# A change to a kernel

A Trainium2 kernel in raw Bass. Each change is traced through the code before it is run; then its result is given, and at the end why.

## The inputs

The reference program's inputs, by name, type and shape:

~~~text
L0_attn_x: float32 [4, 2048, 256]
L0_attn_c_attn_w: float32 [768, 256]
L0_attn_c_attn_b: float32 [768]
L0_attn_q2l_w: float32 [32, 16]
L0_attn_q2l_b: float32 [32]
L0_attn_kv2l_w: float32 [32, 16]
L0_attn_kv2l_b: float32 [32]
L0_attn_l2o_w: float32 [16, 32]
L0_attn_l2o_b: float32 [16]
L0_attn_wqk_w: float32 [32, 32]
L0_attn_wqk_b: float32 [32]
L0_attn_cproj_w: float32 [256, 256]
L0_attn_cproj_b: float32 [256]
L0_ffn_rw1: float32 [256, 1024]
L0_ffn_rb1: float32 [1024]
L0_ffn_rw2: float32 [1024, 8]
L0_ffn_rb2: float32 [8]
L0_ffn_ew1: float32 [8, 256, 1024]
L0_ffn_eb1: float32 [8, 1024]
L0_ffn_ew2: float32 [8, 1024, 256]
L0_ffn_eb2: float32 [8, 256]
~~~

## The kernel

This version passes the check below. Parts that the changes do not touch are left out, as marked.

~~~python
from contextlib import ExitStack
import numpy as np
import concourse.bass as bass
from concourse import mybir
F32 = mybir.dt.float32
F32R = mybir.dt.float32r
BF16 = mybir.dt.bfloat16
U32 = mybir.dt.uint32
ALU = mybir.AluOpType
ACT = mybir.ActivationFunctionType
AX = mybir.AxisListType
P = 128
B, T, C = 4, 2048, 256
N = B * T
H, HD, L = 16, 16, 32
HG = P // L
G = H // HG
CH = 512
NC = T // CH
TT = CH // P
KC = C // P
# ... lines 22 to 34 left out
    def sem(self, name):
        return self.ctx.enter_context(self.nc.semaphore(f"{self.stage}_{name}"))
def project_heads(nc, a, d):
# ... lines 38 to 40 left out
    with ExitStack() as ctx:
        s = Scope(nc, ctx, "proj")
        sb, ps, sem = s.sb, s.ps, s.sem
# ... lines 44 to 82 left out
        consts_in = sem("consts_in")
        filled = sem("filled")
        folded = sem("folded")
# ... lines 86 to 110 left out
        loads = [
# ... lines 112 to 139 left out
        def _(pool):
            def load(chunk, buf):
                pool.dma_start(xt[:, buf], xt_src[chunk]).then_inc(xt_in[buf], 16)
            def low_x(c):
# ... lines 144 to 151 left out
                if more:
                    pool.wait_ge(x_split, chunks(c, 1, 1))
                    load(nxt, buf)
# ... lines 155 to 161 left out
            load(0, 0)
            load(1, 1)
# ... lines 164 to 166 left out
        def _(sp):
            for dst, src in loads:
                sp.dma_start(dst, src).then_inc(consts_in, 16)
# ... lines 170 to 192 left out
        def _(pe):
            pe.wait_ge(consts_in, 16 * len(loads))
# ... lines 195 to 199 left out
            last.then_inc(folded, 1)
            nc.tensor.matmul(fin_q[:, 0:G], fold_q[:], b_cq[:], start=True, stop=True)
            nc.tensor.matmul(fin_q[:, G:2 * G], fold_k[:], b_ck[:], start=True, stop=True)
            nc.tensor.matmul(fin_k[:, 0:P], rot[:, 0], wqk[:], start=True, stop=True).then_inc(folded, 1)
# ... lines 204 to 247 left out
        def _(act):
# ... lines 249 to 274 left out
            act.wait_ge(consts_in, 16 * len(loads))
# ... lines 276 to 281 left out
        def _(dve):
# ... lines 283 to 286 left out
            dve.wait_ge(consts_in, 16 * len(loads))
            dve.wait_ge(folded, 2)
# ... lines 289 to 292 left out
            for high, _, src in split:
                nc.vector.tensor_copy(high, src).then_inc(high_weights, 1)
            nc.vector.tensor_copy(rot_r[:], rot[:, 1]).then_inc(weights_ready, 1)
            for i, (high, low, src) in enumerate(split):
                dve.wait_ge(high_weights, i + 1)
                nc.vector.tensor_tensor(low, src, high.bitcast(F32), ALU.subtract).then_inc(weights_ready, 1)
            nc.vector.tensor_scalar(b_q[:], fin_q[:, 0:G], b_small[:, 0:1], None, ALU.add).then_inc(weights_ready, 1)
            nc.vector.tensor_scalar(b_k[:], fin_q[:, G:2 * G], b_small[:, 1:2], None, ALU.add).then_inc(weights_ready, 1)
            dve.wait_ge(filled, 3)
            dve.wait_ge(weights_ready, WEIGHTS)
            def rope(c):
# ... lines 304 to 307 left out
                for i, (x, bias, table, dst) in enumerate(outs):
# ... lines 309 to 312 left out
                    nc.vector.scalar_tensor_tensor(dst, lat[par][x][:], bias[:, g:g + 1], table[:, at],
                                                   ALU.add, ALU.mult).then_inc(roped, 1)
            def finish(c):
# ... lines 316 to 318 left out
                nc.vector.tensor_tensor(k_full[:, par], fin_k[:], k_cos[:, c[1] % OPS], ALU.add).then_inc(k_full_done, 1)
# ... lines 320 to 326 left out
            def values(c):
                buf = c[1] // G % 2
                for pair in range(2):
                    dve.wait_ge(v_ready, chunks(c, 2, pair + 1))
                    dve.wait_ge(v_out[buf], chunks(c, 16 * G, FREE, bufs=2))
                    for t in range(2):
                        last = nc.vector.tensor_tensor(
                            v_tok[:, buf, 2 * pair + t, :, 0:HD],
                            v_ps[pair][:, t, :].rearrange("p (h e) -> p h e", e=HD),
                            b_v[:].rearrange("p (h e) -> p h e", e=HD), ALU.add)
# ... lines 337 to 350 left out
KS = [(p, c, kt) for p in range(2) for c in range(NC) for kt in range(TT * (c + 1))]
KSG = len(KS) // 2
MU = [(c, j, t, kb) for c in range(NC) for j in range(HG) for t in range(TT) for kb in range(c + 1)]
MUG = len(MU)
PER_STEP = MUG // KSG
LEAD = 5 * HG * TT
CHUNK_END = [TT * (c + 1) * (c + 2) // 2 for c in range(NC)]
MU_END = [HG * TT * (c + 1) * (c + 2) // 2 for c in range(NC)]
def maxima_ending(k):
    done = LEAD + PER_STEP * (k + 1)
# ... lines 361 to 364 left out
def attend(nc, a, d):
    ITS = SLOTS // 2
    NK = len(KS)
    with ExitStack() as ctx:
        s = Scope(nc, ctx, "att")
        sb, ps, sem = s.sb, s.ps, s.sem
# ... lines 371 to 385 left out
        score_ps = [ps(f"score{i}", [P, CH]) for i in range(3)]
# ... lines 387 to 389 left out
        consts_in = sem("consts_in")
# ... lines 391 to 400 left out
        exped = sem("exped")
# ... lines 402 to 411 left out
        loads = [(mask_f[:], a["mask"]), (ident[:], a["ident"])]
# ... lines 413 to 415 left out
        def misc_uses():
            out = []
            for k in range(NK):
# ... lines 419 to 423 left out
            if maxima_ending(NK - 1) is not None:
                out.append(("max", maxima_ending(NK - 1)))
# ... lines 426 to 432 left out
        def max_bank(u):
            return (u - LEAD) % 3
        uses = misc_uses()
        assert len(uses) == MISC_BODY, uses
        def first_of_chunk(k):
            return KS[k][2] == 0
        def chunk_step(k):
            return NC * KS[k][0] + KS[k][1]
        def last_step(n):
            return (n // NC) * KSG + CHUNK_END[n % NC]
        def load(sp, slot, par, c):
            for dst, f in ((q_st[0:L, c], 0), (q_st[L:2 * L, c], 0), (q_st[2 * L:3 * L, c], 1),
                           (k_st[0:L, par, c], 2), (k_st[L:2 * L, par, c], 3), (k_st[2 * L:3 * L, par, c], 2)):
                sp.dma_start(dst.bitcast(F32), qk_src[slot, c, f]).then_inc(loaded[c], 16)
            sp.dma_start(v_st[:, par, c], d["v"][slot, c]).then_inc(loaded[c], 16)
        def put_shift(sp, m):
            for row, src in ((3 * L, max_high), (3 * L + 1, max_low)):
                sp.dma_start(q_st[row:row + 1, m % NC].rearrange("p j (t n) -> p (j t) n", n=P).bitcast(F32),
                             src[:, m % 2].bitcast(F32)).then_inc(shift_in[m % 2], 16)
        @block.sync
        def _(sp):
            for dst, src in loads:
                sp.dma_start(dst, src).then_inc(consts_in, 16)
            for c in range(NC):
                load(sp, 0, 0, c)
# ... lines 458 to 460 left out
            with sp.Fori(0, B) as b, sp.Fori(0, G // 2) as gp:
# ... lines 462 to 464 left out
                for k in range(NK + 1):
                    n = chunk_step(k - 1) if k else None
                    if k and (k == NK or first_of_chunk(k)):
                        sp.wait_ge(weighted, it * NK + k)
                        load(sp, slot[n // NC + 1], (n // NC + 1) % 2, n % NC)
                    m = maxima_ending(k - 1) if k else None
                    if m is not None:
                        sp.wait_ge(max_split, it * (2 * NC) + (m + 1 + FREE))
                        put_shift(sp, m)
                    n = 2 * NC - 1 if k == NK else sums_at(k)
                    if n is not None:
                        sp.wait_ge(y_done, it * (2 * NC) + (n + 1 + FREE))
                        sp.dma_start(d["y"][b, n % NC, :, :, bass.ds(cols[n // NC], HG * HD)],
                                     y[:, n % 2].rearrange("p t j e -> p t (j e)")).then_inc(y_out[n % 2], 16)
            for i in range(2):
                sp.wait_ge(y_out[i], 16 * ITS * NC + FREE)
            for c in range(NC):
                sp.wait_ge(loaded[c], 112 * (SLOTS + 1))
            for i in range(2):
                sp.wait_ge(shift_in[i], 32 * (ITS * NC + 1))
        @block.tensor
        def _(pe):
            def max_unit(base, u, wait_free=True):
                group, r = divmod(u, MUG)
                c, j, t, kb = MU[r]
                par = group % 2
                if r == 0 or MU[r - 1][0] != c:
                    pe.wait_ge(loaded[c], base * (2 * 112) + 112 * (group + 1))
                if wait_free:
                    pe.wait_ge(unit_reduced, base * (2 * MUG) + (u - 1 if (u - LEAD) % (2 * MUG) < 2 else u - 2))
                width = CH if kb < c else (t + 1) * P
                out = max_ps[max_bank(u)]
                last = nc.tensor.matmul(out[:, 0:width], q_st[0:3 * L, c, j, t * P:(t + 1) * P],
                                        k_st[0:3 * L, par, kb, j, 0:width], start=True, stop=(kb < c))
                if kb == c:
                    last = nc.tensor.matmul(out[:, width - P:width], ident_b[:], mask[:], start=False, stop=True)
                last.then_inc(unit_scored, 1)
            def misc_free(it, use):
                before = [what for what, _ in uses[:max(use - MISC_HEAD, 0)]]
                if use:
                    pe.wait_ge(max_split, it * (2 * NC) + ((min(use, MISC_HEAD) + before.count("max")) + FREE))
                if use >= MISC_HEAD:
                    pe.wait_ge(y_done, it * (2 * NC) + (before.count("sum") + FREE))
            def transpose_max(it, m, use):
                pe.wait_ge(max_combined, it * (2 * NC) + (m + 1))
                misc_free(it, use)
                nc.tensor.transpose(misc[0:HG * TT, 0:P], neg_max[:, m % 2], ident[:]).then_inc(misc_ready, 1)
            def turn_sums(it, n, use):
                pe.wait_ge(acc_read, it * (2 * NC) + (n + 1))
                misc_free(it, use)
                for t in range(TT):
                    last = nc.tensor.transpose(misc[:, t * P:(t + 1) * P], y_raw[:, n % 2, t * P:(t + 1) * P], ident[:])
# ... lines 517 to 532 stand in the diff
                p, c, kt = KS[k]
                diag = kt >= TT * c
                pe.wait_ge(exped, exps_through(HG * (k + 1)))
                if diag:
                    before = (NC * p + c) * TT + (kt - TT * c)
                    pe.wait_ge(masked, it * (2 * NC * TT) + (before + 1))
                if kt == 0 and k:
                    pe.wait_ge(acc_read, it * (2 * NC) + (NC * p + c))
                q0 = max(kt - TT * c, 0) * P
                for j in range(HG):
                    last = nc.tensor.matmul(acc[j * L:(j + 1) * L, q0:CH], v_st[:, p, kt // TT, kt % TT, j * L:(j + 1) * L],
                                            probs[:, k % 4, j, q0:CH], start=(kt == 0), stop=(kt == TT * (c + 1) - 1),
                                            skip_group_check=True)
                last.then_inc(weighted, 1)
            pe.wait_ge(consts_in, 16 * len(loads))
            pe.wait_ge(ones_set, 3)
            for u in range(LEAD):
                max_unit(0, u, wait_free=(u >= 2))
# ... lines 551 to 570 stand in the diff
                if maxima_ending(NK - 1) is not None:
                    transpose_max(it, maxima_ending(NK - 1), MISC_HEAD + use)
                    use += 1
                turn_sums(it, 2 * NC - 1, MISC_HEAD + use)
        @block.scalar
        def _(act):
            def read_acc(it, n):
                act.wait_ge(weighted, it * NK + last_step(n))
                act.wait_ge(y_done, it * (2 * NC) + (max(n - 1, 0) + FREE))
                nc.scalar.activation(y_raw[:, n % 2], acc[:], ACT.Copy).then_inc(acc_read, 1)
            with act.Fori(0, ITS) as it:
                for k in range(NK):
                    p, c, kt = KS[k]
                    q0 = max(kt - TT * c, 0) * P
                    if k >= 4:
                        act.wait_ge(weighted, it * NK + (k - 3))
                    for j in range(HG):
                        act.wait_ge(scored, it * (HG * NK) + (HG * k + j + 1))
                        nc.scalar.activation(probs[:, k % 4, j, q0:CH], score_ps[(HG * k + j) % 3][:, q0:CH],
                                             ACT.Exp).then_inc(exped, 1)
                    if k and first_of_chunk(k):
                        read_acc(it, chunk_step(k) - 1)
                read_acc(it, 2 * NC - 1)
        @block.gpsimd
        def _(pool):
            zero = pool.to_reg(0.0)
            with pool.Fori(0, ITS) as it:
                for k in range(NK):
                    p, c, kt = KS[k]
                    if kt < TT * c:
                        continue
                    q0 = (kt - TT * c) * P
                    pool.wait_ge(exped, it * (HG * NK) + HG * (k + 1))
                    pool.sem_inc(edge_due, 1)
                    edge = probs[:, k % 4, :, q0:q0 + P]
                    nc.gpsimd.affine_select(out=edge, in_=edge, pattern=[[0, HG], [1, P]], compare_op=ALU.is_ge,
                                            fill=zero, base=0, channel_multiplier=-1).then_inc(masked, 1)
        @block.vector
        def _(dve):
            nc.vector.memset(k_st[3 * L:3 * L + 2].bitcast(F32), 1.0).then_inc(ones_set, 1)
            dve.wait_ge(consts_in, 16 * len(loads))
            nc.vector.tensor_copy(mask[:], mask_f[:]).then_inc(ones_set, 1)
            nc.vector.tensor_copy(ident_b[:], ident[:]).then_inc(ones_set, 1)
            def reduce_unit(base, u):
                r = u % MUG
                c, j, t, kb = MU[r]
                m = NC * (u // MUG) + c
                width = CH if kb < c else (t + 1) * P
                dve.wait_ge(unit_scored, base * (2 * MUG) + (u + 1))
                nc.vector.tensor_reduce(partial_max[:, m % 2, j * TT + t, kb:kb + 1], max_ps[max_bank(u)][:, 0:width],
                                        AX.X, ALU.max).then_inc(unit_reduced, 1)
# ... lines 622 to 642 left out
            for u in range(LEAD):
# ... lines 644 to 648 left out
            with dve.Fori(0, ITS) as it:
                use = 0
                for k in range(NK):
                    for i in range(PER_STEP):
                        reduce_unit(it, LEAD + PER_STEP * k + i)
# ... lines 654 to 659 left out
                    if maxima_ending(k) is not None:
                        combine_max(it, maxima_ending(k), LEAD + PER_STEP * (k + 1))
                if maxima_ending(NK - 1) is not None:
                    split_max(it, maxima_ending(NK - 1), MISC_HEAD + use)
# ... lines 664 to 666 left out
SUBS = 2
DROPPED = 65536
def mix_and_route(nc, a, d, keep_on_chip):
# ... lines 670 to 673 left out
    with ExitStack() as ctx:
        s = Scope(nc, ctx, "mix")
        sb, ps, sem = s.sb, s.ps, s.sem
# ... lines 677 to 681 left out
        cproj_b = sb("cproj_b", [P, C])
# ... lines 683 to 685 left out
        rb1 = sb("rb1", [P, MC])
        rw2 = sb("rw2", [P, MC, L])
        rb2 = sb("rb2", [P, TT, E])
        ident = sb("ident", [P, P])
        fold8 = sb("fold8", [P, E])
        before_f = sb("before_f", [P, P])
        before = sb("before", [P, P], BF16)
        ones_b = sb("ones_b", [P, P], BF16)
        rev = sb("rev", [P, E])
        head_map = sb("head_map", [64, 64])
        bias_col = sb("bias_col", [64, P])
        ones = sb("ones", [64, P])
        w_out = sb("w_out", [P, KC, C])
        b_out = sb("b_out", [P, C])
        eps = sb("eps", [P, 1])
        zero_rows = sb("zero_rows", [P, 2048])
        yr = sb("yr", [P, SUBS, TT, C])
        yt = sb("yt", [P, KC, CH])
        xr = sb("xr", [P, SUBS, TT, C])
        xb = sb("xb", [P, SUBS, TT, C])
        z = sb("z", [P, SUBS, TT, C])
        x1 = sb("x1", [P, ROUND, TT, C])
        stats = sb("stats", [P, SUBS, TT, 6])
        moments = sb("moments", [P, SUBS, TT, 2])
        std = sb("std", [P, SUBS, TT])
        rstd = sb("rstd", [P, SUBS, TT])
        shift = sb("shift", [P, SUBS, TT])
        x1t_high = sb("x1t_high", [P, KC, CH], F32R)
        x1t_low = sb("x1t_low", [P, KC, CH], F32R)
        hid = sb("hid", [P, MC, CH])
        l2 = sb("l2", [P, CH])
        logits = sb("logits", [P, TT, E])
        rest = sb("rest", [P, TT, E])
        top = sb("top", [P, 2, TT])
        cand = sb("cand", [P, 2, TT, E])
        rank = sb("rank", [P, 2, TT])
        hot = sb("hot", [P, 2, TT, E])
        hot_b = sb("hot_b", [P, SUBS, TT, E], BF16)
        seen = sb("seen", [P, E])
        seen_add = sb("seen_add", [P, E])
        seen_b = sb("seen_b", [P, SUBS, E], BF16)
        at_pos = sb("at_pos", [P, 2, TT, E])
        pos = sb("pos", [P, 2 * TT])
        fits = sb("fits", [P, 2 * TT])
        slot = sb("slot", [P, 2 * TT])
        off = sb("off", [P, 2 * TT])
        clipped = sb("clipped", [P, 2 * TT])
        scatter_idx = sb("scatter_idx", [P, SUBS, 2 * TT], U32)
        mix_ps = [ps(f"mix{i}", [P, 2, C]) for i in range(2)]
        xt_ps = [ps(f"xt{i}", [P, CH]) for i in range(2)]
# ... lines 736 to 741 stand in the diff
        disp_zeroed = sem("disp_zeroed")
        chunk_in = [sem(f"chunk_in{i}") for i in range(SUBS)]
        biased = sem("biased")
        mixed = sem("mixed")
        z_done = sem("z_done")
        stats_done = sem("stats_done")
        moments_done = sem("moments_done")
        aggr_due = sem("aggr_due")
        std_done = sem("std_done")
        rstd_done = sem("rstd_done")
        norm_ready = sem("norm_ready")
        x1_done = sem("x1_done")
        turned = sem("turned")
        high_done = sem("high_done")
        rw1_split = sem("rw1_split")
        turned_copied = sem("turned_copied")
        x1t_split = sem("x1t_split")
        hid_ready = sem("hid_ready")
        hid_done = sem("hid_done")
        l2_ready = sem("l2_ready")
        l2_copied = sem("l2_copied")
        logits_ready = sem("logits_ready")
        step_done = sem("step_done")
        hot_done = sem("hot_done")
        pos_ready = sem("pos_ready")
        pos_read = sem("pos_read")
        slots_done = sem("slots_done")
        scatter_due = sem("scatter_due")
        scattered = [sem(f"scattered{i}") for i in range(ROUND)]
        rows_free = sem("rows_free")
        x1_out = [sem(f"x1_out{i}") for i in range(ROUND)]
        for free in (z_done, turned_copied, l2_copied, pos_read, *x1_out, hid_ready, logits_ready, x1_done,
                     hid_done, mixed, x1t_split):
            nc.sync.sem_inc(free, FREE)
        nc.sync.sem_inc(rows_free, ROUND)
        block = ctx.enter_context(nc.Block())
        loads = [
            (l2o[:], a["l2o"]), (kv2l[:], a["kv2l"]), (kv2l_b[:], a["kv2l_b"]), (l2o_b[:], a["l2o_b"]),
            (cproj[:], a["cproj_t"].rearrange("(g r) n -> r g n", r=64)), (cproj_b[:], a["cproj_b"]),
            (rw1[:], a["rw1"].rearrange("(k p) n -> p k n", p=P)), (rb1[:], a["rb1"]),
# ... lines 782 to 787 stand in the diff
        x_src = a["x"].rearrange("(i t p) c -> i p t c", p=P, t=TT)
        def after(c, k):
            return c[0], c[1] + k
        def count(c, per, plus=0, bufs=1):
            body, r = c
            return body * (ROUND // bufs * per) + (r // bufs * per + plus)
        def run_steps(engine, step):
            step((0, 0))
            with engine.Fori(0, BODIES) as it:
                for r in range(1, ROUND + 1):
                    step((it, r))
            for c in range(BODIES * ROUND + 1, NCH):
                step((0, c))
        def is_first(c):
            return isinstance(c[0], int) and c[1] == 0
        def is_last(c, ahead):
            return isinstance(c[0], int) and c[1] + ahead >= NCH
        @block.sync
        def _(sp):
            def load(chunk, buf):
                sp.dma_start(yr[:, buf], d["y"].rearrange("b c p t n -> (b c) p t n")[chunk]).then_inc(chunk_in[buf], 16)
                sp.dma_start(xr[:, buf], x_src[chunk]).then_inc(chunk_in[buf], 16)
            def store(c, chunk):
# ... lines 811 to 820 stand in the diff
            sp.wait_ge(turned, KC)
            sp.wait_ge(biased, 1)
            load(2, 0)
            store((0, 0), 0)
            def step(c):
                chunk = {k: c[0] * ROUND + (c[1] + k) for k in (1, 3)}
                if not isinstance(c[0], int):
                    chunk = {k: sp.snap(v) for k, v in chunk.items()}
                if not is_last(c, 3):
                    sp.wait_ge(turned, count(c, 2 * KC, 3 * KC))
                    sp.wait_ge(biased, count(c, 1, 2))
                    load(chunk[3], (c[1] + 3) % SUBS)
                if not is_last(c, 1):
                    store(after(c, 1), chunk[1])
                if not is_first(c):
                    done = after(c, -1)
                    sp.wait_ge(scattered[done[1] % ROUND], count(done, 16 * 2 * TT, 16 * 2 * TT, bufs=ROUND))
                    sp.sem_inc(rows_free, 1)
            run_steps(sp, step)
            for i in range(ROUND):
                sp.wait_ge(x1_out[i], 16 * NCH // ROUND + FREE)
        @block.gpsimd
        def _(pool):
            pool.memset(eps[:], EPS).then_inc(set_up, 1)
            pool.memset(ones[:], 1.0).then_inc(set_up, 1)
            pool.memset(seen[:], 0.0).then_inc(set_up, 1)
# ... lines 847 to 853 stand in the diff
                pool.wait_ge(chunk_in[sub], count(c, 32, 32, bufs=SUBS))
                if c[1] >= SUBS:
                    pool.wait_ge(z_done, count(c, 2, 2 - 2 * SUBS + FREE))
                nc.gpsimd.tensor_tensor(xb[:, sub], xr[:, sub], b_out[:].unsqueeze(1).broadcast_to([P, TT, C]),
                                        ALU.add).then_inc(biased, 1)
            def scatter(c):
                pool.wait_ge(slots_done, count(c, 1, 1))
                pool.sem_inc(scatter_due, 1)
                pool.wait_ge(disp_zeroed, 16 * E)
                for kt in range(2 * TT):
                    pool.indirect_dma_start(
                        d["disp"], bass.IndirectOffsetOnAxis(ap=scatter_idx[:, c[1] % SUBS, kt:kt + 1], axis=0),
                        x1[:, c[1] % ROUND, kt % TT, :], None, bounds_check=last_slot, oob_is_err=False,
                    ).then_inc(scattered[c[1] % ROUND], 16)
            def step(c):
                if not is_first(c):
                    scatter(after(c, -1))
                if not is_last(c, 2):
                    bias(after(c, 2))
            bias((0, 0))
            bias((0, 1))
            run_steps(pool, step)
            scatter((0, NCH - 1))
            for i in range(ROUND):
# ... lines 878 to 884 stand in the diff
            pe.wait_ge(folded, 3)
            for g in range(G):
                half = 64 * (g % 2)
                nc.tensor.matmul(mix_ps[1][half:half + 64, g // 2, :], head_map[:], cproj[:, g], start=True, stop=True)
            for g in range(G):
# ... lines 890 to 895 stand in the diff
                    for t in range(TT):
                        last = nc.tensor.transpose(xt_ps[k][:, t * P:(t + 1) * P], source(t)[:, k * P:(k + 1) * P], ident[:])
                    last.then_inc(turned, 1)
            def turn_x1(c):
                pe.wait_ge(x1_done, count(c, TT, TT + FREE))
                turn(lambda t: x1[:, c[1] % ROUND, t], lambda k: pe.wait_ge(turned_copied, count(c, KC, k + 1 + FREE)))
            def turn_y(c):
                pe.wait_ge(chunk_in[c[1] % SUBS], count(c, 32, 32, bufs=SUBS))
                turn(lambda t: yr[:, c[1] % SUBS, t], lambda k: None if is_first(c) else
                     pe.wait_ge(x1t_split, count(c, KC, k + 1 - KC + FREE)))
            def mix(c):
                pe.wait_ge(turned_copied, count(c, KC, KC + FREE))
                for i in range(2):
                    if not is_first(c):
                        pe.wait_ge(z_done, count(c, 2, i - 1 + FREE))
                    for t in range(2):
                        for k in range(KC):
                            last = nc.tensor.matmul(mix_ps[i][:, t, :], yt[:, k, (2 * i + t) * P:(2 * i + t + 1) * P],
                                                    w_out[:, k], start=(k == 0), stop=(k == KC - 1))
                    last.then_inc(mixed, 1)
            def router(c, m):
                if m == 0:
                    pe.wait_ge(x1t_split, count(c, 2, 2 + FREE))
                if not is_first(c) or m >= 2:
                    pe.wait_ge(hid_done, count(c, MC, m - 1 + FREE))
                terms = [(w, x, k) for k in range(KC) for w, x in ((rw1_high, x1t_high), (rw1_high, x1t_low), (rw1_low, x1t_high))]
                for i, (w, x, k) in enumerate(terms):
                    last = nc.tensor.matmul(hid_ps[m % 2][:], w[:, k, m * P:(m + 1) * P], x[:, k, :],
                                            start=(i == 0), stop=(i == len(terms) - 1))
                last.then_inc(hid_ready, 1)
            def router_out(c):
                pe.wait_ge(hid_done, count(c, MC, MC + FREE))
                pe.wait_ge(l2_copied, count(c, 1, FREE))
                for m in range(MC):
                    j = m % HG
                    last = nc.tensor.matmul(l2_ps[j * L:(j + 1) * L, :], rw2[:, m, :], hid[:, m, :],
                                            start=(m < HG), stop=(m >= HG), skip_group_check=True)
                last.then_inc(l2_ready, 1)
                pe.wait_ge(l2_copied, count(c, 1, 1 + FREE))
                pe.wait_ge(pos_read, count(c, 1, FREE))
                for t in range(TT):
                    last = nc.tensor.matmul(small[:, 0, t, :], l2[:, t * P:(t + 1) * P], fold8[:], start=True, stop=True)
                last.then_inc(logits_ready, 1)
            def positions(c):
                pe.wait_ge(hot_done, count(c, 1, 1))
                for t in range(TT):
                    nc.tensor.matmul(small[:, 1, t, :], before[:], hot_b[:, c[1] % SUBS, t, :], start=True, stop=False)
                    for t0 in range(t):
                        nc.tensor.matmul(small[:, 1, t, :], ones_b[:], hot_b[:, c[1] % SUBS, t0, :], start=False, stop=False)
                    last = nc.tensor.matmul(small[:, 1, t, :], ones_b[:], seen_b[:, c[1] % SUBS, :], start=False, stop=True)
                last.then_inc(pos_ready, 1)
            def step(c):
                ahead = not is_last(c, 1)
                turn_x1(c)
                if ahead:
                    turn_y(after(c, 1))
                for m in range(MC):
                    router(c, m)
                    if m == 1 and ahead:
                        mix(after(c, 1))
                    if m == 1 and not is_first(c):
                        positions(after(c, -1))
                router_out(c)
            turn_y((0, 0))
            mix((0, 0))
            run_steps(pe, step)
            positions((0, NCH - 1))
# ... lines 963 to 969 stand in the diff
                nc.scalar.activation(std[:, c[1] % SUBS], moments[:, c[1] % SUBS, :, 1], ACT.Sqrt,
                                     bias=eps[:]).then_inc(std_done, 1)
            def norm(c, tiles):
                sub, buf = c[1] % SUBS, c[1] % ROUND
                act.wait_ge(norm_ready, count(c, 1, 1))
                act.wait_ge(rows_free, count(c, 1, 1))
                act.wait_ge(x1_out[buf], count(c, 16, FREE, bufs=ROUND))
                for t in tiles:
                    nc.scalar.activation(x1[:, buf, t], z[:, sub, t], ACT.Identity, bias=shift[:, sub, t:t + 1],
                                         scale=rstd[:, sub, t:t + 1]).then_inc(x1_done, 1)
            def copy_y(c):
                for k in range(KC):
                    act.wait_ge(turned, count(c, 2 * KC, k + 1))
                    if not is_first(c):
                        act.wait_ge(mixed, count(c, 2, FREE))
                    nc.scalar.activation(yt[:, k], xt_ps[k][:], ACT.Copy).then_inc(turned_copied, 1)
            def step(c):
                ahead = not is_last(c, 1)
                for k in range(KC):
                    act.wait_ge(turned, count(c, 2 * KC, KC + k + 1))
                    act.wait_ge(hid_ready, count(c, MC, FREE))
                    nc.scalar.activation(x1t_high[:, k], xt_ps[k][:], ACT.Copy).then_inc(high_done, 1)
                if ahead:
                    copy_y(after(c, 1))
                for m in range(MC):
                    act.wait_ge(hid_ready, count(c, MC, m + 1 + FREE))
                    nc.scalar.activation(hid[:, m], hid_ps[m % 2][:], ACT.Relu, bias=rb1[:, m:m + 1]).then_inc(hid_done, 1)
                    if m == 4 and ahead:
                        deviation(after(c, 1))
                    if m >= 5 and ahead:
                        norm(after(c, 1), range(m - 5, TT if m == MC - 1 else m - 4))
                act.wait_ge(l2_ready, count(c, 1, 1))
                act.wait_ge(logits_ready, count(c, 1, FREE))
                nc.scalar.activation(l2[:], l2_ps[:], ACT.Copy).then_inc(l2_copied, 1)
            copy_y((0, 0))
            deviation((0, 0))
            norm((0, 0), range(TT))
            run_steps(act, step)
        @block.vector
# ... lines 1009 to 1022 stand in the diff
                for k in range(KC):
                    dve.wait_ge(high_done, count(c, KC, k + 1))
                    nc.vector.tensor_tensor(x1t_low[:, k], xt_ps[k][:], x1t_high[:, k].bitcast(F32),
                                            ALU.subtract).then_inc(x1t_split, 1)
            def moments_of(c):
                sub = c[1] % SUBS
                for i in range(2):
                    dve.wait_ge(mixed, count(c, 2, i + 1 + FREE))
                    dve.wait_ge(biased, count(c, 1, 1))
                    if c[1] >= SUBS:
                        dve.wait_ge(x1_done, count(c, TT, TT - TT * SUBS + FREE))
                    nc.vector.tensor_tensor(z[:, sub, 2 * i:2 * i + 2], mix_ps[i][:], xb[:, sub, 2 * i:2 * i + 2],
                                            ALU.add).then_inc(z_done, 1)
                for t in range(TT):
                    if t % 2 == 0:
                        dve.wait_ge(z_done, count(c, 2, t // 2 + 1 + FREE))
                    nc.vector.bn_stats(stats[:, sub, t], z[:, sub, t]).then_inc(stats_done, 1)
                for t in range(TT):
                    dve.wait_ge(stats_done, count(c, TT, t + 1))
                    dve.sem_inc(aggr_due, 1)
                    nc.vector.bn_aggr(moments[:, sub, t], stats[:, sub, t]).then_inc(moments_done, 1)
                dve.wait_ge(std_done, count(c, 1, 1))
                nc.vector.reciprocal(rstd[:, sub], std[:, sub]).then_inc(rstd_done, 1)
                dve.wait_ge(rstd_done, count(c, 1, 1))
                nc.vector.scalar_tensor_tensor(shift[:, sub], moments[:, sub, :, 0], -1.0, rstd[:, sub],
                                               ALU.mult, ALU.mult).then_inc(norm_ready, 1)
            STEPS = 22
            def chained(c, first, steps):
                for i, issue in enumerate(steps):
                    issue().then_inc(step_done, 1)
                    dve.wait_ge(step_done, count(c, STEPS, first + i + 1))
                return len(steps)
            rev_b = rev[:].unsqueeze(1).broadcast_to([P, TT, E])
            def wide(ap):
                return ap.unsqueeze(2).broadcast_to([P, TT, E])
            def choose(c):
                dve.wait_ge(logits_ready, count(c, 1, 1 + FREE))
                v = nc.vector
                sub, ci = c[1] % SUBS, c[0] * ROUND + c[1]
                n = chained(c, 0, [lambda: v.tensor_tensor(logits[:], small[:, 0], rb2[:], ALU.add)])
                for k, vals in enumerate((logits, rest)):
                    n += chained(c, n, [
                        lambda: v.tensor_reduce(top[:, k], vals[:], AX.X, ALU.max),
                        lambda: v.tensor_tensor(cand[:, k], vals[:], wide(top[:, k]), ALU.is_equal),
                        lambda: v.tensor_tensor(cand[:, k], cand[:, k], rev_b, ALU.mult),
                        lambda: v.tensor_reduce(rank[:, k], cand[:, k], AX.X, ALU.max),
                        lambda: v.tensor_tensor(hot[:, k], wide(rank[:, k]), rev_b, ALU.is_equal),
                    ])
                    if k == 0:
                        n += chained(c, n, [
                            lambda: v.scalar_tensor_tensor(rest[:], hot[:, 0], -3.0e38, logits[:], ALU.mult, ALU.add)])
# ... lines 1074 to 1076 left out
                nc.vector.tensor_tensor(hot_b[:, sub], hot[:, 0], hot[:, 1], ALU.add).then_inc(hot_done, 1)
                dve.wait_ge(hot_done, count(c, 1, 1))
                n += chained(c, n, [
                    lambda: v.tensor_reduce(seen_add[:], hot_b[:, sub].rearrange("p t e -> p e t"), AX.X, ALU.add),
                    lambda: v.tensor_tensor(seen[:], seen[:], seen_add[:], ALU.add)])
                return n
            def place(c, n):
# ... lines 1084 to 1091 left out
                n += chained(c, n, [
                    lambda: v.tensor_reduce(pos[:], at_pos[:].rearrange("p k t e -> p (k t) e"), AX.X, ALU.add),
                    lambda: v.tensor_scalar(fits[:], pos[:], float(CAP), None, ALU.is_lt),
                    lambda: v.tensor_scalar(off[:], fits[:], -float(DROPPED), float(DROPPED + E * CAP), ALU.mult, ALU.add),
                    lambda: v.scalar_tensor_tensor(slot[:], flat, -float(CAP), pos[:], ALU.mult, ALU.add)])
                dve.wait_ge(rows_free, count(c, 1, ROUND - 1))
                n += chained(c, n, [
                    lambda: v.tensor_tensor(scatter_idx[:, sub], slot[:], off[:], ALU.add),
                    lambda: v.tensor_scalar(clipped[:], pos[:], float(CAP - 1), float(E * CAP), ALU.min, ALU.add)])
                v.tensor_copy(kept[:, ci], fits[:])
                v.scalar_tensor_tensor(gather_idx[:, ci], flat, -float(CAP), clipped[:], ALU.mult, ALU.add).then_inc(slots_done, 1)
# ... lines 1103 to 1114 left out
def experts(nc, a, d):
    ITS = E // SUBS
    HALVES = SUBS * CAP // CH
    with ExitStack() as ctx:
        s = Scope(nc, ctx, "exp")
        sb, ps, sem = s.sb, s.ps, s.sem
# ... lines 1121 to 1136 left out
        xt_ps = [ps(f"xt{i}", [P, CH]) for i in range(KC)]
# ... lines 1138 to 1164 left out
        def _(sp):
            def load_rows(h, q):
                sp.dma_start(rows[:, q], rows_src[h]).then_inc(rows_in[q], 16)
            def load_weights(e, sub):
                for dst, src in ((w1[:, sub], a["ew1"][e].rearrange("(k p) n -> p k n", p=P)),
                                 (w2[:, sub], a["ew2"][e].rearrange("(m p) n -> p m n", p=P))):
                    sp.dma_start(dst, src).then_inc(w_in[sub], 16)
            def load_biases(e, sub):
                for dst, src in ((b1[:, sub], a["eb1"][e]), (b2[:, sub], a["eb2"][e])):
                    sp.dma_start(dst, src).then_inc(b_in[sub], 16)
# ... lines 1175 to 1200 left out
        def _(pe):
            pe.wait_ge(ident_in, 16)
            def turn(it, q):
                pe.wait_ge(rows_in[q % HALVES], it * 16 + 16 * (q // HALVES + 1))
                for k in range(KC):
                    pe.wait_ge(turned_copied, it * (KC * HALVES) + ((KC * q + max(k - 1, 0) if q or k else 0) + FREE))
                    for t in range(TT):
                        last = nc.tensor.transpose(xt_ps[k][:, t * P:(t + 1) * P], rows[:, q % HALVES, t, k * P:(k + 1) * P], ident[:])
# ... lines 1209 to 1244 left out
        def _(act):
# ... lines 1246 to 1251 left out
            def rows_of(it, q):
                for k in range(KC):
                    act.wait_ge(turned, it * (KC * HALVES) + (KC * q + k + 1))
                    act.wait_ge(hid_ready, it * (MC * HALVES) + (max(MC * (q - 1), 0) + FREE))
                    nc.scalar.activation(rows_high[:, q % 2, k], xt_ps[k][:], ACT.Copy).then_inc(rows_high_done, 1)
# ... lines 1257 to 1274 left out
        def _(dve):
# ... lines 1276 to 1280 left out
            def rows_of(it, q):
                for k in range(KC):
                    dve.wait_ge(rows_high_done, it * (KC * HALVES) + (KC * q + k + 1))
                    nc.vector.tensor_tensor(rows_low[:, q % 2, k], xt_ps[k][:], rows_high[:, q % 2, k].bitcast(F32),
                                            ALU.subtract).then_inc(turned_copied, 1)
            def add_bias(it, q):
# ... lines 1287 to 1289 left out
                for i in range(2):
                    dve.wait_ge(eo_ready, it * (2 * HALVES) + (2 * q + i + 1 + FREE))
                    nc.vector.tensor_tensor(eo[:, q % 2, 2 * i:2 * i + 2], eo_ps[i][:],
                                            b2[:, q // 2].unsqueeze(1).broadcast_to([P, 2, C]), ALU.add).then_inc(eo_done, 1)
# ... lines 1294 to 1307 left out
def combine(nc, a, d, keep_on_chip, out):
# ... lines 1309 to 1311 left out
    with ExitStack() as ctx:
        s = Scope(nc, ctx, "fin")
        sb, sem = s.sb, s.sem
# ... lines 1315 to 1353 left out
        def _(pool):
            pool.memset(eps[:], EPS).then_inc(set_up, 1)
            for ci in range(NCH):
                if ci >= SUBS:
                    pool.wait_ge(z_done, TT * (ci - 1))
                for kt in range(2 * TT):
                    pool.indirect_dma_start(
                        eo[:, ci % SUBS, kt, :], None, d["eo"],
                        bass.IndirectOffsetOnAxis(ap=gather_idx[:, ci, kt:kt + 1], axis=0),
                    ).then_inc(gathered[ci % SUBS], 16)
        @block.sync
        def _(sp):
            def load(ci, sub):
                sp.dma_start(x1[:, sub].rearrange("p t c -> p (t c)"), d["x1"][ci]).then_inc(x1_in[sub], 16)
            def body(it, ci, ahead):
                for sub in range(SUBS):
                    if ahead is not None:
                        sp.wait_ge(half_done, it * (SUBS * TT) + TT * (sub + 1))
                        load(ahead[sub], sub)
                    sp.wait_ge(result_done, it * (SUBS * TT) + (TT * (sub + 1) + FREE))
                    sp.dma_start(out_dst[ci[sub]], result[:, sub]).then_inc(stored[sub], 16)
            for sub in range(SUBS):
                load(sub, sub)
# ... lines 1377 to 1396 left out
        def _(dve):
# ... lines 1398 to 1400 left out
            nc.vector.tensor_scalar(total[:], ratio[:], 1.0, None, ALU.add).then_inc(weights, 1)
# ... lines 1402 to 1409 left out
            with dve.Fori(0, ITS) as it:
                for sub in range(SUBS):
# ... lines 1412 to 1416 left out
                    for t in range(TT):
                        nc.vector.scalar_tensor_tensor(half_z[:, sub, t], eo[:, sub, t], w_here[:, sub, t:t + 1], x1[:, sub, t],
                                                       ALU.mult, ALU.add).then_inc(half_done, 1)
                    for t in range(TT):
                        dve.wait_ge(half_done, it * (SUBS * TT) + (TT * sub + t + 1))
                        nc.vector.scalar_tensor_tensor(z[:, sub, t], eo[:, sub, TT + t], w_here[:, sub, TT + t:TT + t + 1],
                                                       half_z[:, sub, t], ALU.mult, ALU.add).then_inc(z_done, 1)
# ... lines 1424 to 1453 left out
def laid_out(w):
# ... lines 1455 to 1460 left out
    return {
# ... lines 1462 to 1477 left out
        "cproj_b": np.tile(w["L0_attn_cproj_b"], (P, 1)),
# ... lines 1479 to 1519 left out
~~~

## The check

Each version is built for the chip and then run in the instruction-level simulator with its race detector on. The run must end, and the outputs must be finite and agree with the reference within bounds. A version can fail by a data race, a semaphore race, a deadlock, NaN or inf, wrong values, a read of memory that it has not written, or a refusal by the build. The simulator fills memory that was never written with NaN and refuses most reads of bytes that still belong to an earlier tile.

## Change 1, to the kernel above

~~~diff
--- before.py
+++ after.py
@@ -517,16 +517,16 @@
                 last.then_inc(misc_ready, 1)
             def exps_through(h):
                 return exps_next + (h - HG * NK)
-            def score(it, k, j):
-                p, c, kt = KS[k]
-                n = NC * p + c
+            def score(it, k, j, exps_through=exps_through):
+                p, c, kt = KS[k % NK]
+                n = NC * p + c + 2 * NC * (k // NK)
                 h = HG * k + j
                 if kt == 0 and j == 0:
                     pe.wait_ge(shift_in[n % 2], it * (32 * NC) + 32 * (n // 2 + 1))
                 if h >= 3:
-                    pe.wait_ge(exped, exps_through(h - 2))
+                    pe.wait_ge(exped, exps_through(h - 1 if k == NK and j < 2 else h - 2))
                 q0 = max(kt - TT * c, 0) * P
-                nc.tensor.matmul(score_ps[h % 3][:, q0:CH],
+                nc.tensor.matmul(score_ps[h % (HG * NK) % 3][:, q0:CH],
                                  k_st[:, p, kt // TT, j, (kt % TT) * P:(kt % TT + 1) * P],
                                  q_st[:, c, j, q0:CH], start=True, stop=True).then_inc(scored, 1)
             def weigh(it, k):
@@ -551,20 +551,23 @@
                 if u + 1 in MU_END:
                     m = MU_END.index(u + 1)
                     transpose_max(0, m, m)
+            for j in range(HG):
+                score(0, 0, j, exps_through=lambda h: h)
             with pe.Fori(0, ITS) as it:
                 use = 0
                 exps_next = pe.snap((it + 1) * (HG * NK))
-                for j in range(HG):
-                    score(it, 0, j)
                 for k in range(NK):
                     for j in range(HG):
-                        if k + 1 < NK:
-                            score(it, k + 1, j)
-                        max_unit(it, LEAD + PER_STEP * k + j)
+                        score(it, k + 1, j)
+                        if k < NK - 1:
+                            max_unit(it, LEAD + PER_STEP * k + j)
                     if k and maxima_ending(k - 1) is not None:
                         transpose_max(it, maxima_ending(k - 1), MISC_HEAD + use)
                         use += 1
                     weigh(it, k)
+                    if k == NK - 1:
+                        for j in range(HG):
+                            max_unit(it, LEAD + PER_STEP * k + j)
                     if sums_at(k) is not None:
                         turn_sums(it, sums_at(k), MISC_HEAD + use)
                         use += 1
@@ -736,6 +739,7 @@
         hid_ps = [ps(f"hid{i}", [P, CH]) for i in range(2)]
         l2_ps = ps("l2", [P, CH])
         small = ps("small", [P, 2, TT, E])
+        fold_in = sem("fold_in")
         consts_in = sem("consts_in")
         set_up = sem("set_up")
         folded = sem("folded")
@@ -782,6 +786,7 @@
             (rw2[:, :, 0:E], a["rw2"].rearrange("(m p) n -> p m n", p=P)), (rb2[:], a["rb2"]), (ident[:], a["ident"]),
             (fold8[:], a["fold8"]), (before_f[:], a["before"]), (rev[:], a["rev"]),
         ]
+        FOLD_LOADS = 6
         SET_UP = 7
         FOLDED = 8
         disp_rows = d["disp"].rearrange("(i p r) c -> i p (r c)", p=P, r=8)
@@ -811,10 +816,12 @@
                 sp.wait_ge(x1_done, count(c, TT, TT + FREE))
                 buf = c[1] % ROUND
                 sp.dma_start(d["x1"][chunk], x1[:, buf].rearrange("p t c -> p (t c)")).then_inc(x1_out[buf], 16)
-            for c in range(SUBS):
-                load(c, c)
-            for dst, src in loads:
+            for dst, src in loads[:FOLD_LOADS]:
+                sp.dma_start(dst, src).then_inc(fold_in, 16)
+            load(0, 0)
+            for dst, src in loads[FOLD_LOADS:]:
                 sp.dma_start(dst, src).then_inc(consts_in, 16)
+            load(1, 1)
             sp.wait_ge(set_up, SET_UP)
             for i in range(E):
                 sp.dma_start(disp_rows[i], zero_rows[:]).then_inc(disp_zeroed, 16)
@@ -847,7 +854,7 @@
             pool.memset(seen_b[:], 0.0).then_inc(set_up, 1)
             pool.memset(zero_rows[:], 0.0).then_inc(set_up, 1)
             pool.memset(ones_b[:], 1.0).then_inc(set_up, 1)
-            pool.wait_ge(folded, FOLDED)
+            pool.wait_ge(folded, FOLDED - 2)
             last_slot = pool.to_reg(E * CAP - 1)
             def bias(c):
                 sub = c[1] % SUBS
@@ -878,7 +885,7 @@
                 pool.wait_ge(scattered[i], 16 * 2 * TT * NCH // ROUND)
         @block.tensor
         def _(pe):
-            pe.wait_ge(consts_in, 16 * len(loads))
+            pe.wait_ge(fold_in, 16 * FOLD_LOADS)
             pe.wait_ge(set_up, SET_UP)
             nc.tensor.matmul(mix_ps[0][0:64, 0, 0:64], l2o[:], kv2l[:], start=True, stop=True)
             nc.tensor.matmul(mix_ps[0][0:64, 0, 64:65], l2o[:], kv2l_b[:], start=True, stop=True).then_inc(folded, 1)
@@ -890,6 +897,7 @@
                 last = nc.tensor.matmul(xt_ps[0][:, 0:C], bias_col[:], cproj[:, g], start=(g == 0), stop=(g == G - 1))
             last.then_inc(folded, 1)
             pe.wait_ge(folded, FOLDED)
+            pe.wait_ge(consts_in, 16 * (len(loads) - FOLD_LOADS))
             def turn(source, wait_free):
                 for k in range(KC):
                     wait_free(k)
@@ -963,7 +971,7 @@
         @block.scalar
         def _(act):
             act.wait_ge(set_up, SET_UP)
-            act.wait_ge(consts_in, 16 * len(loads))
+            act.wait_ge(consts_in, 16 * (len(loads) - FOLD_LOADS))
             nc.scalar.activation(rw1_high[:], rw1[:], ACT.Copy).then_inc(rw1_split, 1)
             def deviation(c):
                 act.wait_ge(moments_done, count(c, TT, TT))
@@ -1009,14 +1017,15 @@
         def _(dve):
             nc.vector.memset(rw2[:, :, E:L], 0.0).then_inc(set_up, 1)
             dve.wait_ge(set_up, SET_UP)
-            dve.wait_ge(consts_in, 16 * len(loads))
+            dve.wait_ge(fold_in, 16 * FOLD_LOADS)
             dve.wait_ge(folded, 1)
             nc.vector.tensor_copy(head_map[:], mix_ps[0][0:64, 0, 0:64]).then_inc(folded, 1)
             nc.vector.tensor_scalar(bias_col[:], ones[:], mix_ps[0][0:64, 0, 64:65], l2o_b[:], ALU.mult, ALU.add).then_inc(folded, 1)
             dve.wait_ge(folded, 4)
             nc.vector.tensor_copy(w_out[:], mix_ps[1][:]).then_inc(folded, 1)
+            nc.vector.tensor_tensor(b_out[:], xt_ps[0][:, 0:C], cproj_b[:], ALU.add).then_inc(folded, 1)
+            dve.wait_ge(consts_in, 16 * (len(loads) - FOLD_LOADS))
             nc.vector.tensor_copy(before[:], before_f[:]).then_inc(folded, 1)
-            nc.vector.tensor_tensor(b_out[:], xt_ps[0][:, 0:C], cproj_b[:], ALU.add).then_inc(folded, 1)
             dve.wait_ge(rw1_split, 1)
             nc.vector.tensor_tensor(rw1_low[:], rw1[:], rw1_high[:].bitcast(F32), ALU.subtract).then_inc(folded, 1)
             def split_x1(c):
~~~

### Trace

1. Hunks in order.
- `score`: gains an `exps_through` parameter. `KS[k % NK]`, `n` extended past 2·NC, the `exped` wait for k == NK, and the bank index `h % (HG * NK) % 3` over `score_ps[0..2]`.
- PE main loop: the scores of k=0 move ahead of `Fori`, and each trip issues `score(it, NK, j)` at its last step. The `max_unit` calls of k=79 move behind `weigh`. Touches `scored`, `exped`, `weighted`, `shift_in`, `unit_scored`.
- mix: new semaphore `fold_in`, and `FOLD_LOADS = 6`.
- mix SP: six loads on `fold_in`, then `load(0, 0)`, the rest on `consts_in`, then `load(1, 1)`.
- mix Pool: waits `folded` at FOLDED - 2 = 6.
- mix PE: waits `fold_in` first, and `consts_in` after `folded`.
- mix ACT: `consts_in` count reduced.
- mix DVE: `fold_in` first, `b_out` ahead of the `consts_in` wait and of `before`.

2. Constants: NC=4, TT=4, HG=4. KS holds 4+8+12+16 = 40 steps per p, so NK=80, KSG=40 and HG·NK=320. MUG=160, PER_STEP=4, LEAD = 5·4·4 = 80. CHUNK_END=[4,12,24,40].

3. Preloop scores: `score(0, 0, j, exps_through=lambda h: h)` gives n=0 and waits `shift_in[0]` for 32, as trip 0 did before. The first `put_shift` stands in lines 458-460, left out. The final SP wait of 32·(ITS·NC+1) does count one more put per parity than the loop's, which fits it. For j=3, h=3 and the wait is `exped` >= 1. ACT enters its own loop at once, takes `scored` >= 1 and exps score 0, so PE gets past. Banks are 0,1,2,0.

4. Middle trip, it=0, k=1: `score(0, 2, 0)` has h=8 and waits exps_through(6) = 320 + 6 - 320 = 6, so exps 0..5 are done. Bank 8%3=2 was last used by h=5. This is the old rule and it holds. Before its exps ACT waits for `weighted` from k=4 on, at k-3, which stays behind PE's weighing.

5. Last step, k=79: which banks do the new scores take? The body's last ones are h=317 in bank 2, h=318 in bank 0 and h=319 in bank 1. The new ones are h=320 in bank 0, 321 in bank 1, 322 in bank 2 and 323 in bank 0.
- h=320 waits exps_through(319), a count of 319, so exps 0..318 are done and bank 0 is free.
- h=321 waits 320, so exp 319 is done and bank 1 is free.
- h=322 waits 320, which covers bank 2.
- h=323 waits exps_through(321) = 321 in trip 0. It reuses bank 0 of h=320, so it needs the exp of score 320.
So no bank is overwritten early. ACT's next trip reads `(HG * k + j) % 3`, which is 0,1,2,0 and agrees.

6. Who makes `exped` reach 321? Only ACT's `activation(... ACT.Exp).then_inc(exped, 1)`. One ACT trip yields 320 of these. The 321st is k=0, j=0 of trip 1, and before it ACT must pass `read_acc(it, 2 * NC - 1)`, the last call of trip 0. That call runs `act.wait_ge(weighted, it * NK + last_step(n))`, where last_step(7) = 1·40 + CHUNK_END[3] = 80. So ACT holds until `weighted` is 80.

7. Who makes `weighted` reach 80? `weigh(0, 79)`, by its `last.then_inc(weighted, 1)`. In the PE loop the inner `for j in range(HG)` issues `score(it, k + 1, j)` for all four j, and `weigh(it, k)` comes after it. At k=79 PE reaches `score(0, 80, 3)` and waits there for `exped` >= 321, with `weighted` at 79. The PE's waits run in its program order, and the Trainium skill's tensor engine page lets only LDWEIGHTS be pulled ahead of matmuls, never a matmul past a wait. So weigh 79 cannot start.

8. Is there a way out? If ACT's read came after the next exps there would be none of this, but `read_acc(it, 2 * NC - 1)` closes the trip body. Could `weighted` be raised elsewhere? The printed increments are only those of `weigh`, and SP's wait `it * NK + k` confirms 80 per trip. The old order had score(it+1,0,3) after weigh 79, so the ring is new. Moreover, in the last trip, it = ITS-1, the wait would be for ITS·320+1, while ACT makes ITS·320 exps in all, so even without the ring that last wait is never met. The hang is certain on every schedule.

9. Other waits of this hunk: `score(it, 80, 0)` has n=8 and asks `shift_in[0]` >= it·128 + 160. That is the value which trip it+1 asked before. The maximum concerned ends at unit 320+16 = 336 = 80 + 4·(63+1), hence at k=63, and SP puts its shift at its k=64. It is met. The moved `max_unit` calls at k=79 keep their order among themselves. The transpose ahead of weigh 79 depends on maxima_ending(78), with done = 80+316 = 396, not a chunk end (320+48=368 and 320+96=416 lie on either side).

10. mix, for completeness: the first six loads are l2o, kv2l, kv2l_b, l2o_b, cproj and cproj_b, which is all that the folding matmuls, `bias_col` and `b_out` read from loads. ACT reads rw1 behind `consts_in` >= 16·(len-6), all of that semaphore's DMAs. PE's `ident` use comes behind its new `consts_in` wait. `folded` counts: PE 1, DVE 3, the printed last PE increment 4 (lines 890-895 stand partly in the diff; DVE's wait of 4 fits), w_out 5, b_out 6, before 7, rw1_low 8. Pool at 6 therefore has `b_out`, since the vector engine's queue is FIFO. `load(0, 0)` and `load(1, 1)` write untouched buffers. No fault found here.

11. Weighing: the mix hunks hold, and the score banks are guarded correctly. But the guard on j=3 of the wrapped step asks for an exp that ACT can only do after `read_acc`, which needs the weigh PE has queued behind that very score. The attention stage should stop at the end of trip 0, before mix starts, with no earlier race seen. The forecast is a deadlock.

Verdict before the run: it deadlocks (chance of passing: 3 in 100).

### Result

The version deadlocked.

~~~text
DeadlockException: Deadlock detected!
simulate(): machine quiescent with 8 timeline(s) still parked — deadlock:
  Core 0: ACT waits for PE, PE waits for ACT.
  The program has branches, so an instruction said to be still to come may never run.
  Core 0: ACT is stuck at I-8960 (RegisterAlu, just before kernel.py:583): att_weighted (Sem144) is 79 and must be >= 80. PE I-4106 (Matmult, kernel.py:543) adds 1 on each pass of its loop, and PE is stuck in that loop at I-7365; 79 more instructions would add to it.
  Core 0: PE is stuck at I-7365 (Matmult, kernel.py:529): att_exped (Sem141) is 320 and must be >= 321. ACT I-7414 (Activation, kernel.py:592) adds 1 on each pass of its loop, and ACT is stuck in that loop at I-8960; 319 more instructions would add to it.
  Core 0: DVE is stuck at I-10763 (TensorReduce, kernel.py:623): att_unit_scored (Sem132) is 396 and must be >= 397. PE I-4073 (Matmult, kernel.py:500) adds 1 on each pass of its loop, and PE is stuck in that loop at I-7365; 319 more instructions would add to it.
  Core 0: SP is stuck at I-16898 (FusedRegOps, just before kernel.py:446): att_weighted (Sem144) is 79 and must be >= 80. PE I-4106 (Matmult, kernel.py:543) adds 1 on each pass of its loop, and PE is stuck in that loop at I-7365; 79 more instructions would add to it.
  Core 0: PL is stuck at I-8977 (EventSemaphore, just before kernel.py:609): att_exped (Sem141) is 320 and must be >= 324. ACT I-7414 (Act
~~~

## Trying a fix

Steps 5 to 8 found it: PE's `att_exped` stands at 320 against 321 in `score`, and ACT's `att_weighted` at 79 against 80 in `read_acc`. Deferring only the wrapped j=3 score to the next trip's head breaks the ring and step 8's unmet last-trip wait.

~~~diff
--- before.py
+++ after.py
@@ -552,12 +552,14 @@
                     m = MU_END.index(u + 1)
                     transpose_max(0, m, m)
-            for j in range(HG):
+            for j in range(HG - 1):
                 score(0, 0, j, exps_through=lambda h: h)
             with pe.Fori(0, ITS) as it:
                 use = 0
                 exps_next = pe.snap((it + 1) * (HG * NK))
+                score(it, 0, HG - 1)
                 for k in range(NK):
                     for j in range(HG):
-                        score(it, k + 1, j)
+                        if k + 1 < NK or j < HG - 1:
+                            score(it, k + 1, j)
                         if k < NK - 1:
                             max_unit(it, LEAD + PER_STEP * k + j)
~~~

The three wrapped scores need at most 320 exps, so weigh 79 follows. The deferred score waits for `it` * 320 + 1, the exp that frees bank 0, which ACT makes after `read_acc`. Each trip still adds 320 to `scored`; three surplus scores remain at the end, unread. Their inputs come from the wrapped loads and shift, partly set up in left-out lines. The hidden risk is the mix stage, not yet run, though its `folded` counts hold. Chance of passing: 88 in 100.

The patched version passed the check.

The patched version passes, which confirms that with j=3 deferred no engine hangs, the last trip included, and that the mix stage now runs; it was not run on a chip. The patch cures the fault. It gives up issuing that one score ahead of the trip's end, and leaves `lambda h: h` without a call, since its scores have h below 3. The mix hunks were not tested alone.

## Why change 1 failed

Each engine meets its waits in program order, so a wait hangs when the event it needs lies behind work queued after that wait on the same engine; the code shows this at `score` and `read_acc`. Before the change all four scores of a new trip were issued after weigh 79, so ACT could pass `read_acc` and go on to the exp that j=3 needs. A chip would hang too.

The trace in hindsight. The forecast of a deadlock was right, and steps 5 to 7 decided it. Step 8's last-trip shortfall is right by count but was not run, since the first trip already hangs. Step 3 leaned on left-out lines for the first `put_shift`; the result supports it, as PE got past the early scores. Step 9's chunk ends rest on a `maxima_ending` whose body is partly left out; the DVE line agrees with its unit count. Step 10 is wrong that lines 890-895 stand only partly in the diff: all six are printed there, so its `folded` counts can be read in full. The failing run stopped in the attention stage, and the patched version keeps the mix hunks and passes.

To carry over. When work is moved ahead of other work on the same engine, as here from the next loop trip into this one, check for each moved instruction whether any of its waits needs an event that comes only after the work now queued behind it. Here three scores fit ahead, one for each score bank, because the fourth must wait for the exp of the first.
